# Earlier start of the first graph tile in phase 1, and a two-part drain of the last expert tile in phase 3

A Trainium2 kernel in raw Bass, reviewed for correctness before it was run.

## The reference

~~~python
import numpy as np
import jax
import jax.numpy as jnp
def _softmax(x, axis=-1):
    return jax.nn.softmax(x, axis=axis)
def _gelu(x):
    return jax.nn.gelu(x, approximate=True)
def _silu(x):
    return jax.nn.silu(x)
def _sigmoid(x):
    return jax.nn.sigmoid(x)
def _layernorm(x, axis=-1, eps=1e-05):
    m = jnp.mean(x, axis=axis, keepdims=True)
    v = jnp.var(x, axis=axis, keepdims=True)
    return (x - m) / jnp.sqrt(v + eps)
def _scatter_add(tgt, idx, src, axis=0):
    return tgt.at[idx].add(src)
def _segment_sum(src, seg, n):
    return jax.ops.segment_sum(src, seg, n)
kernel_name = 'mk_gps_d1_gnn_r8_09d5c0'
def setup_inputs(seed: int=0):
    np.random.seed(seed)
    _w = jnp.asarray
    def _rec_inputs():
        import jax
        import jax.numpy as jnp
        _gk = jax.random.key(seed)
        x = -0.0003713 + 1 * jax.random.normal(jax.random.fold_in(_gk, 1), (12500, 256), jnp.float32)
        src = jax.random.randint(jax.random.fold_in(_gk, 2), (200000,), 0, 12500, jnp.int32)
        dst = jnp.minimum((12500 * jax.random.uniform(jax.random.fold_in(_gk, 3), (200000,)) ** 2.0).astype(jnp.int32), 99999)
        _o = jnp.argsort(dst, stable=True)
        src = src[_o]
        dst = dst[_o]
        return (x, src, dst)
    x, src, dst = _rec_inputs()
    def _L0_gnn_setup():
        import jax, jax.numpy as jnp
        import numpy as np
        N, IN_CH, HEADS, OUT_CH, E = (6250, 256, 4, 64, 100000)
        key = jax.random.key(seed)
        k1, k2, k3, k4, k5 = jax.random.split(key, 5)
        x = jax.random.normal(k1, (N, IN_CH), dtype=jnp.float32)
        edge_index = jax.random.randint(k2, (2, E), 0, N, dtype=jnp.int64)
        bw = float(np.sqrt(6.0 / (IN_CH + HEADS * OUT_CH)))
        ba = float(np.sqrt(6.0 / (HEADS + OUT_CH)))
        weight = jax.random.uniform(k3, (IN_CH, HEADS * OUT_CH), jnp.float32, -bw, bw)
        attn_l = jax.random.uniform(k4, (HEADS, OUT_CH), jnp.float32, -ba, ba)
        attn_r = jax.random.uniform(k5, (HEADS, OUT_CH), jnp.float32, -ba, ba)
        return {'x': x, 'edge_index': edge_index, 'weight': weight, 'attn_l': attn_l, 'attn_r': attn_r}
    _L0_gnn_all = _L0_gnn_setup()
    _L0_gnn_in = {k: v for k, v in _L0_gnn_all.items() if k in ('weight', 'attn_l', 'attn_r')}
    del _L0_gnn_all
    def _L0_mix_setup():
        import jax, jax.numpy as jnp
        import numpy as np
        NUM_HEADS = 8
        key = jax.random.key(seed)
        ks = jax.random.split(key, 5)
        B, N, C = (8, 2048, 256)
        x = jax.random.normal(ks[0], (B, N, C), dtype=jnp.float32)
        Wq = jax.random.normal(ks[1], (C, C), dtype=jnp.float32) * 0.02
        Wkv = jax.random.normal(ks[2], (2 * C, C), dtype=jnp.float32) * 0.02
        Wproj = jax.random.normal(ks[3], (C, C), dtype=jnp.float32) * 0.02
        bproj = jnp.zeros((C,), dtype=jnp.float32)
        return {'x': x, 'Wq': Wq, 'Wkv': Wkv, 'Wproj': Wproj, 'bproj': bproj}
    _L0_mix_all = _L0_mix_setup()
    _L0_mix_in = {k: v for k, v in _L0_mix_all.items() if k in ('Wq', 'Wkv', 'Wproj', 'bproj')}
    del _L0_mix_all
    def _L0_ffn_setup():
        import math
        import jax, jax.numpy as jnp
        import numpy as np
        CAPACITY_FACTOR = 1.25
        key = jax.random.key(seed)
        ks = jax.random.split(key, 5)
        B, L, D, F, E = (8, 1024, 256, 1024, 8)
        h = jax.random.normal(ks[0], (B, L, D), dtype=jnp.float32)
        gate_w = jax.random.normal(ks[1], (D, E), dtype=jnp.float32) * 0.02
        gate_b = jnp.zeros((E,), dtype=jnp.float32)
        w1 = jax.random.normal(ks[2], (E, D, F), dtype=jnp.float32) * (1.0 / math.sqrt(D))
        b1 = jnp.zeros((E, F), dtype=jnp.float32)
        w2 = jax.random.normal(ks[3], (E, F, D), dtype=jnp.float32) * (1.0 / math.sqrt(F))
        b2 = jnp.zeros((E, D), dtype=jnp.float32)
        return {'h': h, 'gate_w': gate_w, 'gate_b': gate_b, 'w1': w1, 'b1': b1, 'w2': w2, 'b2': b2}
    _L0_ffn_all = _L0_ffn_setup()
    _L0_ffn_in = {k: v for k, v in _L0_ffn_all.items() if k in ('gate_w', 'gate_b', 'w1', 'b1', 'w2', 'b2')}
    del _L0_ffn_all
    return {'x': x, 'src': src, 'dst': dst, 'L0_gnn_weight': _L0_gnn_in['weight'], 'L0_gnn_attn_l': _L0_gnn_in['attn_l'], 'L0_gnn_attn_r': _L0_gnn_in['attn_r'], 'L0_mix_Wq': _L0_mix_in['Wq'], 'L0_mix_Wkv': _L0_mix_in['Wkv'], 'L0_mix_Wproj': _L0_mix_in['Wproj'], 'L0_mix_bproj': _L0_mix_in['bproj'], 'L0_ffn_gate_w': _L0_ffn_in['gate_w'], 'L0_ffn_gate_b': _L0_ffn_in['gate_b'], 'L0_ffn_w1': _L0_ffn_in['w1'], 'L0_ffn_b1': _L0_ffn_in['b1'], 'L0_ffn_w2': _L0_ffn_in['w2'], 'L0_ffn_b2': _L0_ffn_in['b2']}
def reference(x, src, dst, L0_gnn_weight, L0_gnn_attn_l, L0_gnn_attn_r, L0_mix_Wq, L0_mix_Wkv, L0_mix_Wproj, L0_mix_bproj, L0_ffn_gate_w, L0_ffn_gate_b, L0_ffn_w1, L0_ffn_b1, L0_ffn_w2, L0_ffn_b2):
    import jax
    import jax.numpy as jnp
    def _L0_gnn_ref(x, edge_index, weight, attn_l, attn_r):
        import jax, jax.numpy as jnp
        import numpy as np
        N, IN_CH, HEADS, OUT_CH, E = (6250, 256, 4, 64, 100000)
        heads, out_ch = attn_l.shape
        n = x.shape[0]
        xt = jnp.matmul(x, weight).reshape(-1, heads, out_ch)
        row, col = (edge_index[0], edge_index[1])
        alpha_l = jnp.einsum('ehd,hd->eh', xt[row], attn_l)
        alpha_r = jnp.einsum('ehd,hd->eh', xt[col], attn_r)
        alpha = jax.nn.softmax(jax.nn.leaky_relu(alpha_l + alpha_r, 0.01), axis=1)
        tmp = jnp.einsum('nh,nhd->nd', alpha[:n], xt[col[:n]])
        out = jnp.broadcast_to(tmp[:, None, :], (n, heads, out_ch))
        return out.reshape(n, heads * out_ch)
    def _L0_mix_ref(x, Wq, Wkv, Wproj, bproj):
        import jax, jax.numpy as jnp
        import numpy as np
        NUM_HEADS = 8
        B, N, C = x.shape
        h = NUM_HEADS
        d = C // h
        q = jnp.einsum('bnc,oc->bno', x, Wq).reshape(B, N, h, d).transpose(0, 2, 1, 3)
        kv = jnp.einsum('bnc,oc->bno', x, Wkv).reshape(B, N, 2, h, d)
        k = kv[:, :, 0].transpose(0, 2, 1, 3)
        v = kv[:, :, 1].transpose(0, 2, 1, 3)
        q = jax.nn.elu(q) + 1.0
        k = jax.nn.elu(k) + 1.0
        k_sum = k.sum(axis=2)
        D_inv = 1.0 / jnp.maximum(jnp.einsum('bhnd,bhd->bhn', q, k_sum), 1e-06)
        context = jnp.einsum('bhnd,bhne->bhde', k, v)
        attn = jnp.einsum('bhnd,bhde->bhne', q, context) * D_inv[..., None]
        out = attn.transpose(0, 2, 1, 3).reshape(B, N, C)
        out = jnp.einsum('bnc,oc->bno', out, Wproj) + bproj
        return out
    def _L0_ffn_ref(h, gate_w, gate_b, w1, b1, w2, b2):
        import math
        import jax, jax.numpy as jnp
        import numpy as np
        CAPACITY_FACTOR = 1.25
        B, L, D = h.shape
        E = gate_w.shape[1]
        T = B * L
        C = max(1, math.ceil(CAPACITY_FACTOR * T / E))
        x = h.reshape(T, D)
        logits = x @ gate_w + gate_b
        probs = jax.nn.softmax(logits, axis=-1)
        idx = jnp.argmax(probs, axis=-1)
        prb = jnp.take_along_axis(probs, idx[:, None], axis=1)[:, 0]
        one_hot = jax.nn.one_hot(idx, E, dtype=jnp.float32)
        pos = (jnp.cumsum(one_hot, axis=0) * one_hot).sum(-1).astype(jnp.int32) - 1
        kept = pos < C
        pos_safe = jnp.where(kept, pos, C)
        buf = jnp.zeros((E, C, D), dtype=h.dtype).at[idx, pos_safe].set(x, mode='drop')
        hmid = jax.nn.relu(jnp.einsum('ecd,edf->ecf', buf, w1) + b1[:, None, :])
        ybuf = jnp.einsum('ecf,efd->ecd', hmid, w2) + b2[:, None, :]
        pos_g = jnp.minimum(pos, C - 1)
        y_tok = ybuf[idx, pos_g] * (prb * kept)[:, None]
        y = y_tok.reshape(B, L, D)
        y = jnp.nan_to_num(y, nan=0.0, posinf=10000.0, neginf=-10000.0)
        return y
    edge_index = jnp.stack([src, dst])
    xn = _layernorm(x, axis=-1)
    x = x + _L0_gnn_ref(xn, edge_index, L0_gnn_weight, L0_gnn_attn_l, L0_gnn_attn_r) + _L0_mix_ref(xn[None], L0_mix_Wq, L0_mix_Wkv, L0_mix_Wproj, L0_mix_bproj)[0]
    x = x + _L0_ffn_ref(_layernorm(x, axis=-1)[None], L0_ffn_gate_w, L0_ffn_gate_b, L0_ffn_w1, L0_ffn_b1, L0_ffn_w2, L0_ffn_b2)[0]
    return x
_drawn_inputs = setup_inputs
def setup_inputs(seed=0):
    import zlib
    import numpy as np
    out = dict(_drawn_inputs(seed))
    spreads = {'L0_mix_bproj': (0.0, 0.1),
     'L0_ffn_gate_b': (0.0, 0.1),
     'L0_ffn_b1': (0.0, 0.734),
     'L0_ffn_b2': (0.0, 0.52)}
    factors = {'L0_mix_Wq': 8.0, 'L0_mix_Wkv': 8.0, 'L0_mix_Wproj': 8.0}
    for name, (base, spread) in spreads.items():
        noise = np.random.default_rng([zlib.crc32(name.encode()), seed]).standard_normal(out[name].shape)
        drawn = base * np.exp(spread * noise) if base else spread * noise
        out[name] = jnp.asarray(drawn.astype(out[name].dtype))
    for name, factor in factors.items():
        out[name] = (out[name] * factor).astype(out[name].dtype)
    return out
~~~

## The kernel before

This version passed the check below.

Parts that the change does not touch are left out, as marked.

~~~python
import math
from contextlib import ExitStack
import concourse.bass as bass
from concourse import mybir
ALU = mybir.AluOpType
ACT = mybir.ActivationFunctionType
F32 = mybir.dt.float32
F32R = mybir.dt.float32r
BF16 = mybir.dt.bfloat16
I32 = mybir.dt.int32
AX = mybir.AxisListType
P = 128
EPS = 1e-5
BIG = 1000000.0
ROUND = 12582912.0
def passed(eng, sem):
    eng.sem_inc(sem)
def split_dma(eng, out, in_, parts, sem):
    even = parts // 16 * 16
    eng.dma_start(out[0:even], in_[0:even]).then_inc(sem, 16)
    eng.dma_start(out[even:parts], in_[even:parts]).then_inc(sem, 16)
def over_tiles(eng, step, n):
# ... lines 23 to 28 left out
def gps_layer(nc, x, src, dst, gnn_w, attn_l, attn_r, wq, wkv, wproj, bproj,
              gate_w, gate_b, w1, b1, w2, b2, out):
    N, D = x.shape
    H, DH = attn_l.shape
    E, _, F = w1.shape
    QH = 8
    QD = D // QH
    KC = D // P
    T, J = 125, 4
    TS = T * J
    NS = N // TS
    assert NS * TS == N and NS % 2 == 1
    CAP = -(-5 * N // (4 * E))
    T3 = 124
    TS3 = T3 * J
    ST = -(-CAP // TS3)
    ROWS = ST * TS3
    NF = F // P
    HW = DH + E
    TW = H * HW + H
    XW = TW + H + E
    MW = D + E
    GW = D + 2
    table = nc.dram_tensor("graph_table", [N, TW], F32, kind="Internal").ap()
    table_l = nc.dram_tensor("alpha_l_table", [N, H], F32, kind="Internal").ap()
    NB = E * ROWS // T3
    base = ExitStack()
    def sb_in(stack, name, shape, dt=F32):
        return stack.enter_context(nc.sbuf_tensor(name, shape, dt))
    def ps_in(stack, name, shape):
        return stack.enter_context(nc.psum_tensor(name, shape, F32))
    def sem_in(stack, name):
        return stack.enter_context(nc.semaphore(name))
# ... lines 62 to 68 left out
    with base:
# ... lines 70 to 103 left out
        with ExitStack() as ph, nc.Block() as block:
# ... lines 105 to 228 left out
            @block.gpsimd
            def _(pool):
                nc.gpsimd.memset(ident[:, :], 0.0).then_inc(s_ident0, 1)
                pool.wait_ge(s_ident0, 1)
                nc.gpsimd.affine_select(out=ident[:, :], in_=ident[:, :], compare_op=ALU.not_equal, fill=1.0,
                                        base=0, pattern=[[-1, P]], channel_multiplier=1).then_inc(s_ident1, 1)
                nc.gpsimd.memset(whole, 1.0)
                nc.gpsimd.memset(g_pair, 0.0).then_inc(s_prep_set, 1)
                def rstd_of(s):
                    pool.wait_ge(s_aggr, J * (s + 1))
                    pool.wait_ge(s_xn_ready, s)
                    passed(pool, s_pool_passed)
                    nc.gpsimd.tensor_scalar(rstd[:, :], mv[:, :, 1], EPS, None, ALU.add).then_inc(s_var_ready, 1)
                    pool.wait_ge(s_var_ready, s + 1)
                    nc.gpsimd.tensor_tensor(rstd[:, :], rstd[:, :], mhalf[0:T, :], ALU.pow).then_inc(s_rstd_ready, 1)
                nc.gpsimd.memset(mhalf[:, :], -0.5).then_inc(s_mhalf_set, 1)
                pool.wait_ge(s_mhalf_set, 1)
                rstd_of(0)
                nc.gpsimd.memset(spread_at[:, :, :, :], 0.0)
# ... lines 248 to 255 left out
                rstd_of(1)
                pool.wait_ge(s_later_set, 1)
                nc.gpsimd.affine_select(out=ident_x[:, :], in_=ident_x[:, :], compare_op=ALU.not_equal, fill=1.0,
                                        base=0, pattern=[[-1, T]], channel_multiplier=1).then_inc(s_later_set, 1)
# ... lines 260 to 266 left out
                nc.gpsimd.iota(desc[:, :, :], [[0, J], [-1, E]], base=E, channel_multiplier=0,
                               allow_small_or_imprecise_dtypes=True)
                pool.wait_ge(s_later_set, 2)
                nc.gpsimd.affine_select(out=ident_x[:, :], in_=ident_x[:, :], compare_op=ALU.is_gt, fill=1.0,
                                        base=T, pattern=[[0, T]], channel_multiplier=-1)
# ... lines 272 to 280 left out
                nc.gpsimd.iota(base_b[:, :], [[0, J], [P * T3, E]], base=0, channel_multiplier=0,
                               allow_small_or_imprecise_dtypes=True)
                for j in range(J):
                    for c in range(KC):
                        at = spread_at[:, j, c, :].rearrange("p (h d) -> p h d", d=QD)
                        nc.gpsimd.affine_select(out=at, in_=at, compare_op=ALU.not_equal, fill=1.0,
                                                base=-(j * QH + c * (QH // KC)),
                                                pattern=[[-1, QH // KC], [0, QD]], channel_multiplier=1)
                with pool.Fori(3, NS) as s:
                    rstd_of(s)
            @block.scalar
            def _(act):
                def xn_high(s, par):
                    act.wait_ge(s_xn_ready, s + 1)
                    act.activation(xn_hi[:, par, :, 0:D], xn[:, :, :], ACT.Copy).then_inc(s_xnhi_ready, 1)
                act.wait_ge(s_const1, 1)
                xn_high(0, 0)
                for n, o in enumerate((wq_hi, wk_hi, wv_t, wp_t)):
                    act.wait_ge(s_w_t, n + 1)
                    act.activation(o[:, :, 0:D], psR[n][:, :].rearrange("p (c o) -> p c o", c=KC), ACT.Copy)\
                       .then_inc(s_wsplit, 1)
                act.wait_ge(s_prep_mm, 1)
                act.activation(wg_t, psG[1][:, :].rearrange("p (c o) -> p c o", c=KC), ACT.Copy).then_inc(s_wgt, 1)
                act.wait_ge(s_wa, 4)
                act.wait_ge(s_prep, 6)
                act.activation(wx_hi[:, :, :], wx_f[:, :, :], ACT.Copy).then_inc(s_wsplit, 1)
                def step(s, par, h, last):
                    act.wait_ge(s_t_done, s + 1)
                    for c in range(KC):
                        act.activation(xt_hi[:, c, :], psT[c][:, 0:TS], ACT.Copy).then_inc(s_hit_done, 1)
                    for c in range(KC):
                        act.wait_ge(s_q_mm, KC * s + c + 1)
                        act.wait_ge(s_q_done, KC * s)
                        act.activation(eq[:, c, :], psR[c][:, 0:TS], ACT.Exp).then_inc(s_eq_exp, 1)
                    for n in range(2):
                        act.wait_ge(s_k_mm, 2 * s + n + 1)
                        act.wait_ge(s_k_done, 2 * s)
                        act.activation(ek[:, n, :, :], psR[2 + n][0:T, :].rearrange("p (j o) -> p j o", j=2),
                                       ACT.Exp).then_inc(s_ek_exp, 1)
                    for n in range(2):
                        act.wait_ge(s_k_done, 2 * s + n + 1)
                        act.wait_ge(s_g_done, s)
                        act.activation(k_hi[:, 2 * n:2 * n + 2, :], kf[:, n, :, :], ACT.Copy).then_inc(s_khi_done, 1)
                    if not last:
                        act.wait_ge(s_g_done, s)
                        xn_high(s + 1, 1 - par)
                    for j in range(J):
                        act.wait_ge(s_xt_mm, J * s + j + 1)
                        if j == 0:
                            act.wait_ge(tab_out[par], 48 * h)
                            if not (isinstance(s, int) and s < 2):
                                act.wait_ge(s_xl_done, s - 1)
                        act.activation(tab_sb[:, par, j, :], psR[j][0:T, 0:XW], ACT.Copy).then_inc(s_tab_ready, 1)
                over_tiles(act, step, NS)
            @block.vector
            def _(dve):
# ... lines 337 to 350 left out
                def norm(s, par):
                    dve.wait_ge(s_rstd_ready, s + 1)
                    dve.wait_ge(s_t_done, s)
                    dve.wait_ge(s_xnhi_ready, s)
                    nc.vector.scalar_tensor_tensor(std1[:, par, :], mv[:, :, 1], EPS, rstd[:, :], ALU.add, ALU.mult)\
# ... lines 356 to 360 left out
                def xn_low(s, par):
                    dve.wait_ge(s_xnhi_ready, s + 1)
                    nc.vector.tensor_tensor(xn_lo[:, par, :, 0:D], xn[:, :, :],
                                            xn_hi[:, par, :, 0:D].bitcast(F32), ALU.subtract).then_inc(s_xnlo_ready, 1)
                def x_logits(s, par):
                    dve.wait_ge(s_std1, s + 1)
                    dve.wait_ge(s_tab_ready, J * (s + 1))
                    nc.vector.tensor_tensor(xl_all[:, bass.ds(s, 1), :, :].rearrange("p a j e -> p (a j) e"),
                                            tab_sb[:, par, :, TW + H:XW], wide(std1[:, par, :], E), ALU.mult)\
                      .then_inc(s_xl_done, 1)
                dve.wait_ge(s_ident1, 1)
                nc.vector.tensor_reduce(by_d, ident[:, :].rearrange("p (a d) -> p d a", d=DH), axis=AX.X, op=ALU.add)\
                  .then_inc(s_prep, 1)
                dve.wait_ge(s_prep, 1)
                nc.vector.tensor_copy(same_d.rearrange("p (a d) -> p a d", d=DH),
                                      by_d.rearrange("p (a d) -> p a d", a=1).broadcast_to([P, P // DH, DH]))\
                  .then_inc(s_prep, 1)
                stats(0, 0, 0)
                norm(0, 0)
                xn_low(0, 0)
                dve.wait_ge(s_w_in, 16 * 8)
                dve.wait_ge(s_prep_mm, 1)
                nc.vector.scalar_tensor_tensor(gwc[:, :, :], psG[0][:, 0:E].rearrange("p (a e) -> p a e", a=1)
                                               .broadcast_to([P, KC, E]), -1.0 / D, gate_in, ALU.mult, ALU.add)\
                  .then_inc(s_prep, 1)
                for c in range(KC):
                    ins = nc.vector.tensor_copy(wx_f[:, c, 0:H * HW].rearrange("p (h w) -> p h w", h=H)[:, :, 0:DH],
                                                wg_raw[:, c, :].rearrange("p (h d) -> p h d", h=H))
                dve.wait_ge(s_prep, 3)
                nc.vector.tensor_copy(wx_f[:, :, TW + H:XW], gwc[:, :, :])
                dve.wait_ge(s_prep_mm, 2)
                nc.vector.tensor_copy(wp_t[:, :, D:MW], psG[0][:, 2 * E:4 * E].rearrange("p (c e) -> p c e", c=KC))
                dve.wait_ge(s_prep_set, 1)
                for n in range(P // DH):
                    ins = nc.vector.tensor_copy(g_pair[n * DH:(n + 1) * DH, n * E:(n + 1) * E],
                                                psG[0][n * DH:(n + 1) * DH, E:2 * E])
                ins.then_inc(s_prep, 1)
                for n in range(2):
                    dve.wait_ge(s_wa, 2 * n)
                    nc.vector.tensor_tensor(wprod[:, :, :], wg_raw,
                                            attn_bc[:, n:n + 1, :].broadcast_to([P, KC, D]), ALU.mult).then_inc(s_wa, 1)
                    dve.wait_ge(s_wa, 2 * n + 1)
                    nc.vector.tensor_reduce(wx_f[:, :, H * HW + n * H:H * HW + (n + 1) * H],
                                            wprod[:, :, :].rearrange("p c (h d) -> p c h d", h=H),
                                            axis=AX.X, op=ALU.add).then_inc(s_wa, 1)
                dve.wait_ge(s_prep_mm, 3)
                for c in range(KC):
                    nc.vector.tensor_copy(wx_f[:, c, 0:H * HW].rearrange("p (h w) -> p h w", h=H)[:, :, DH:HW],
                                          psG[0][:, 32 + c * H * E:32 + (c + 1) * H * E].rearrange("p (h e) -> p h e", h=H))\
                      .then_inc(s_prep, 1)
                for n, (hi, lo) in enumerate(((wq_hi, wq_lo), (wk_hi, wk_lo))):
                    dve.wait_ge(s_wsplit, n + 1)
                    nc.vector.tensor_tensor(lo[:, :, :], psR[n][:, :].rearrange("p (c o) -> p c o", c=KC),
                                            hi[:, :, :].bitcast(F32), ALU.subtract).then_inc(s_wsplit_lo, 1)
                dve.wait_ge(s_wsplit, 5)
                nc.vector.tensor_tensor(wx_lo[:, :, :], wx_f[:, :, :], wx_hi[:, :, :].bitcast(F32),
                                        ALU.subtract).then_inc(s_wsplit_lo, 1)
                def step(s, par, h, last):
                    for c in range(KC):
                        dve.wait_ge(s_hit_done, KC * s + c + 1)
                        nc.vector.tensor_tensor(xt_lo[:, c, :], psT[c][:, 0:TS], xt_hi[:, c, :].bitcast(F32),
                                                ALU.subtract).then_inc(s_lot_done, 1)
                    if not (isinstance(s, int) and s == 0):
                        x_logits(s - 1, 1 - par)
                    if not last:
                        stats(s + 1, 1 - par, h + par)
                    for c in range(KC):
                        dve.wait_ge(s_eq_exp, KC * s + c + 1)
                        nc.vector.tensor_scalar(eq[:, c, :], eq[:, c, :], 1.0, None, ALU.min).then_inc(s_eq_min, 1)
                        dve.wait_ge(s_eq_min, KC * s + c + 1)
                        nc.vector.scalar_tensor_tensor(q_all[:, c, bass.ds(s * TS, TS)], psR[c][:, 0:TS], 1.0,
                                                       eq[:, c, :], ALU.add, ALU.max).then_inc(s_q_done, 1)
                    for n in range(2):
                        dve.wait_ge(s_ek_exp, 2 * s + n + 1)
                        nc.vector.tensor_scalar(ek[:, n, :, :], ek[:, n, :, :], 1.0, None, ALU.min).then_inc(s_ek_min, 1)
                        dve.wait_ge(s_ek_min, 2 * s + n + 1)
                        dve.wait_ge(s_khi_done, 2 * s)
                        dve.wait_ge(s_klo_done, 2 * s)
                        nc.vector.scalar_tensor_tensor(kf[:, n, :, :],
                                                       psR[2 + n][0:T, :].rearrange("p (j o) -> p j o", j=2), 1.0,
                                                       ek[:, n, :, :], ALU.add, ALU.max).then_inc(s_k_done, 1)
                    if not last:
                        norm(s + 1, 1 - par)
                    for n in range(2):
                        dve.wait_ge(s_khi_done, 2 * s + n + 1)
                        nc.vector.tensor_tensor(k_lo[:, 2 * n:2 * n + 2, :], kf[:, n, :, :],
                                                k_hi[:, 2 * n:2 * n + 2, :].bitcast(F32),
                                                ALU.subtract).then_inc(s_klo_done, 1)
                    if not last:
                        dve.wait_ge(s_g_done, s)
# ... lines 451 to 457 left out
            def _(pe):
                pe.wait_ge(s_ident1, 1)
                def transposes(s):
                    pe.wait_ge(s_xn_ready, s + 1)
                    pe.wait_ge(s_hit_done, KC * s)
                    pe.wait_ge(s_lot_done, KC * s)
                    for c in range(KC):
                        for j in range(J):
                            ins = nc.tensor.transpose(psT[c][:, j * T:(j + 1) * T], xn[:, j, c * P:(c + 1) * P],
                                                      ident[0:T, 0:T])
                    ins.then_inc(s_t_done, 1)
                transposes(0)
                pe.wait_ge(s_w_in, 16 * 8)
# ... lines 471 to 485 left out
                for c in range(KC):
                    nc.tensor.matmul(psG[0][:, E:2 * E], same_d, gwc[:, c, :], start=c == 0, stop=c == KC - 1)
                for ic in range(KC):
                    for oc in range(KC):
                        ins = nc.tensor.matmul(psG[0][:, (2 + ic) * E:(3 + ic) * E], wqkvp[:, 3, oc, ic * P:ic * P + P],
                                               gwc[:, oc, :], start=oc == 0, stop=oc == KC - 1)
                ins.then_inc(s_prep_mm, 1)
                pe.wait_ge(s_prep, 4)
                pe.wait_ge(s_wgt, 1)
                for ic in range(KC):
                    for oc in range(KC):
                        at = 32 + ic * H * E + oc * 2 * E
                        ins = nc.tensor.matmul(psG[0][:, at:at + 2 * E], wg_t[:, oc, ic * P:ic * P + P], g_pair,
                                               start=True, stop=True)
                ins.then_inc(s_prep_mm, 1)
                pe.wait_ge(s_wsplit, 5)
                pe.wait_ge(s_wsplit_lo, 3)
                def step(s, par, h, last):
                    first = isinstance(s, int) and s == 0
                    pe.wait_ge(s_hit_done, KC * (s + 1))
                    pe.wait_ge(s_lot_done, KC * (s + 1))
                    pe.wait_ge(s_tab_ready, J * s)
                    for c in range(KC):
                        n = 0
                        for wgt, xt in ((wq_hi, xt_hi), (wq_lo, xt_hi), (wq_hi, xt_lo)):
                            for kc in range(KC):
                                ins = nc.tensor.matmul(psR[c][:, 0:TS], wgt[:, kc, c * P:(c + 1) * P], xt[:, kc, :],
                                                       start=n == 0, stop=n == 3 * KC - 1)
                                n += 1
                        ins.then_inc(s_q_mm, 1)
                    for j in range(J):
                        n = 0
                        for xt, wgt in ((xt_hi, wk_hi), (xt_hi, wk_lo), (xt_lo, wk_hi)):
                            for kc in range(KC):
                                ins = nc.tensor.matmul(psR[2 + j // 2][0:T, (j % 2) * D:(j % 2 + 1) * D],
                                                       xt[:, kc, j * T:(j + 1) * T], wgt[:, kc, :],
                                                       start=n == 0, stop=n == 3 * KC - 1)
                                n += 1
                        if j % 2:
                            ins.then_inc(s_k_mm, 1)
                    for j in range(J):
                        if j < KC:
                            pe.wait_ge(s_q_done, KC * s + j + 1)
                        else:
                            pe.wait_ge(s_k_done, 2 * s + j - KC + 1)
                        n = 0
                        for xt, wgt in ((xt_hi, wx_hi), (xt_hi, wx_lo), (xt_lo, wx_hi)):
                            for kc in range(KC):
                                ins = nc.tensor.matmul(psR[j][0:T, 0:XW], xt[:, kc, j * T:(j + 1) * T], wgt[:, kc, :],
                                                       start=n == 0, stop=n == 3 * KC - 1)
                                n += 1
                        ins.then_inc(s_xt_mm, 1)
                    if not last:
                        transposes(s + 1)
                    pe.wait_ge(s_khi_done, 2 * (s + 1))
                    pe.wait_ge(s_klo_done, 2 * (s + 1))
# ... lines 542 to 551 left out
        with ExitStack() as ph, nc.Block() as block:
            def sb2(name, shape, dt=F32):
                return sb_in(ph, name, shape, dt)
            HJ = J * QH
# ... lines 556 to 656 left out
            NATT, NPR, NLG, NROUTE, NPLACE, NAWAY = 7, 3, 3, 11, 4, 9
# ... lines 658 to 704 left out
            @block.gpsimd
            def _(pool):
                def gather(s, par, n):
                    pool.wait_ge(idx_in[par], 16 * n)
                    passed(pool, s_pool_passed)
                    for n, (to, of) in enumerate(((gl, table_l), (gx, table))):
# ... lines 711 to 715 left out
                gather(1, 1, 1)
                pool.wait_ge(s_bg_done, 2)
                for s in range(2):
                    nc.gpsimd.tensor_copy(x_sb[0:T, s, :, D:MW], xl_all[:, s, :, :]).then_inc(s_xl, 1)
                def step(s, par, h, ahead):
                    if ahead > 1:
                        pool.wait_ge(s_pr, NPR * s + 1)
                        gather(s + 2, par, h + 2)
                over_steps(pool, step)
                pool.wait_ge(s_qp_done, KC * (NS - 3))
                nc.gpsimd.memset(q_all[0:T3, 0, KC * F + NF * D + E * D + P:KC * F + NF * D + E * D + P + ST * J * D], 0.0)
            @block.scalar
            def _(act):
                act.preload_act_table_set("natural_log_exp_and_others")
                for c in range(KC):
                    act.wait_ge(s_gt_mm, KC)
                    act.activation(gt_sb[:, c, :], psB[c][:, 0:D], ACT.Copy).then_inc(s_gt_sb_done, 1)
                def inverse_t(s):
                    act.wait_ge(s_inv_mm, s + 1)
                    act.wait_ge(s_b_mm, KC * s)
                    act.activation(inv_t[:, :], inv_at, ACT.Copy).then_inc(s_inv_t, 1)
                def q_copy(s):
                    act.wait_ge(s_d_mm, s)
                    act.activation(q_cur[:, :, :], q_all[:, :, bass.ds(s * TS, TS)], ACT.Copy).then_inc(s_q_cur, 1)
                def hots(s, j):
                    act.activation(at_row[:, j, :], away[:, j, 0:T3], ACT.Relu, bias=1.0, scale=-1.0)\
# ... lines 742 to 1105 left out
        with ExitStack() as ph, nc.Block() as block:
# ... lines 1107 to 1119 left out
            NG = E * ST
# ... lines 1121 to 1193 left out
            LAG = 3
# ... lines 1195 to 1207 left out
            def _(sp):
# ... lines 1209 to 1219 left out
                over_experts(sp, body)
                sp.wait_ge(sc[0], 16 * J * (NG // 2))
                sp.wait_ge(sc[1], 16 * J * (NG // 2))
            @block.gpsimd
            def _(pool):
                def gather(g, slot):
                    if isinstance(g, int) and g < ST:
                        at = row_at[:, J * g:J * (g + 1)]
                    else:
                        at = from_i[:, slot, :]
                        pool.wait_ge(s_o_ready, g - ST + 1)
                        nc.gpsimd.tensor_copy(at, row_at[:, bass.ds(J * g, J)]).then_inc(s_from, 1)
                        pool.wait_ge(s_from, g - ST + 1)
                        passed(pool, s_pool_passed)
                    for j in range(J):
                        pool.indirect_dma_start(out=xr[:, slot, j, :], out_offset=None, in_=out,
                                                in_offset=bass.IndirectOffsetOnAxis(ap=at[:, j:j + 1], axis=0),
                                                bounds_check=N - 1, oob_is_err=False).then_inc(xr_in[slot], 16)
                def scatter(n, par, used):
                    pool.wait_ge(sc[par], 16 * J * used)
                    nc.gpsimd.tensor_copy(to_i[:, par, :], row_at[:, bass.ds(J * (n - 1), J)]).then_inc(s_to, 1)
                    pool.wait_ge(s_to, n)
                    pool.wait_ge(s_o_ready, n)
                    passed(pool, s_pool_passed)
                    for j in range(J):
                        pool.indirect_dma_start(out=out, in_=o_sb[:, par, j, :], in_offset=None,
                                                out_offset=bass.IndirectOffsetOnAxis(ap=to_i[:, par, j:j + 1], axis=0),
                                                bounds_check=N - 1, oob_is_err=False).then_inc(sc[par], 16)
                for g in range(ST):
                    gather(g, g)
                def body(e, last):
                    for st in range(ST):
                        if not is_first(e, st):
                            scatter(ST * e + st, 1 - st % 2, e * (ST // 2) + (st - 1) // 2)
                            if not (last and st > 0):
                                gather(ST * e + st + ST - 1, (st - 1) % ST)
                over_experts(pool, body)
                scatter(NG, 1, NG // 2 - 1)
            @block.scalar
            def _(act):
                def split_w1(f, n):
                    loaded(act, n)
                    act.activation(w1_hi[:, :, f * P:(f + 1) * P], w1_raw[:, :, f * P:(f + 1) * P], ACT.Copy)\
                       .then_inc(s_w1hi, 1)
                def split_w2(f, n):
                    loaded(act, n)
                    act.activation(w2_hi[:, f, :], w2_raw[:, f, :], ACT.Copy).then_inc(s_w2hi, 1)
                def root(g):
                    act.wait_ge(s_aggr, J * (g + 1))
                    act.wait_ge(s_rstd_ready, g)
                    act.activation(std[:, :], mv[:, :, 1], ACT.Sqrt, bias=eps_c[0:T3, :]).then_inc(s_std_ready, 1)
                def normal(g, slot):
                    act.wait_ge(s_nmr_ready, g + 1)
                    act.wait_ge(s_t_done, g)
                    for j in range(J):
                        ins = act.activation(xn3[:, j, :], xr[:, slot, j, :], ACT.Identity, bias=nmr[:, j:j + 1],
                                             scale=rstd[:, j:j + 1])
                    ins.then_inc(s_xn_ready, 1)
                def high_t(g, par):
                    act.wait_ge(s_t_done, g + 1)
                    for c in range(KC):
                        act.activation(xt_hi[:, par, c, :], psX[c][:, 0:TS3], ACT.Copy).then_inc(s_hit, 1)
                act.wait_ge(s_eps_set, 1)
                for f in range(NF):
                    split_w1(f, 1)
                act.wait_ge(s_b1_t, 1)
                act.activation(b1_sb[:, :], psY[0][0][:, 0:E * NF], ACT.Copy).then_inc(s_b1_set, 1)
                root(0)
                normal(0, 0)
                high_t(0, 0)
                act.wait_ge(s_b1_set, 1)
                def times_prob(n, pair):
                    if pair == 0:
                        act.wait_ge(s_yp_done, n - 1)
                        act.wait_ge(s_limits_done, 2 * (n - 1))
                        act.wait_ge(s_fin_done, n - 1)
                    act.wait_ge(s_yb_done, 2 * (n - 1) + pair + 1)
                    for j in range(2 * pair, 2 * pair + 2):
                        ins = act.activation(ys[:, j, :], yb[:, j, :], ACT.Copy, scale=prob[:, bass.ds(J * (n - 1) + j, 1)])
                    ins.then_inc(s_ys_done, 1)
                def body(e, last):
                    for st in range(ST):
                        g, par = ST * e + st, st % 2
                        end = last and st == ST - 1
                        for f in range(NF):
# ... lines 1305 to 1309 left out
                            act.activation(h_hi[:, f % 4, :], psH[f % 2][:, 0:TS3], ACT.Relu,
                                           bias=b1_sb[:, bass.ds(e * NF + f, 1)]).then_inc(s_hhi_ready, 1)
                            act.activation(hf[:, f % 4, :], psH[f % 2][:, 0:TS3], ACT.Relu,
                                           bias=b1_sb[:, bass.ds(e * NF + f, 1)]).then_inc(s_hf_ready, 1)
                            if is_first(e, st):
                                split_w2(f, 1)
# ... lines 1316 to 1335 left out
            def _(dve):
                nc.vector.memset(eps_c[:, :], EPS).then_inc(s_eps_set, 1)
                def split_w1(f, n):
                    dve.wait_ge(s_w1hi, NF * (n - 1) + f + 1)
                    nc.vector.tensor_tensor(w1_lo[:, :, f * P:(f + 1) * P], w1_raw[:, :, f * P:(f + 1) * P],
                                            w1_hi[:, :, f * P:(f + 1) * P].bitcast(F32), ALU.subtract).then_inc(s_w1lo, 1)
                def split_w2(f, n):
                    dve.wait_ge(s_w2hi, NF * (n - 1) + f + 1)
                    nc.vector.tensor_tensor(w2_lo[:, f, :], w2_raw[:, f, :], w2_hi[:, f, :].bitcast(F32),
                                            ALU.subtract).then_inc(s_w2lo, 1)
                def stats(g, slot, n):
                    dve.wait_ge(xr_in[slot], 16 * J * n)
                    for j in range(J):
                        nc.vector.bn_stats(st6[:, j, :], xr[:, slot, j, :]).then_inc(s_stats, 1)
                    dve.wait_ge(s_xn_ready, g)
                    dve.wait_ge(s_stats, J * (g + 1))
# ... lines 1352 to 1360 left out
                def low_t(g, par):
                    for c in range(KC):
                        dve.wait_ge(s_hit, KC * g + c + 1)
                        nc.vector.tensor_tensor(xt_lo[:, par, c, :], psX[c][:, 0:TS3], xt_hi[:, par, c, :].bitcast(F32),
                                                ALU.subtract).then_inc(s_lot, 1)
                for f in range(NF):
                    split_w1(f, 1)
# ... lines 1368 to 1371 left out
                dve.wait_ge(s_b1_set, 1)
                def limits(n):
                    dve.wait_ge(s_ys_done, 2 * n)
                    nc.vector.tensor_scalar(top[:, :, :], ys[:, :, :], 1e4, 1e4, ALU.is_ge, ALU.mult)\
                      .then_inc(s_limits_done, 1)
                    nc.vector.tensor_scalar(bottom[:, :, :], ys[:, :, :], -1e4, 1e4, ALU.is_le, ALU.mult)\
                      .then_inc(s_limits_done, 1)
                def finite(n):
                    nc.vector.tensor_scalar(fin[:, :, :], ys[:, :, :], 0.0, 0.0, ALU.mult, ALU.is_equal)\
                      .then_inc(s_fin_done, 1)
                    dve.wait_ge(s_limits_done, 2 * n)
                    dve.wait_ge(s_o_ready, n - 1)
                    nc.vector.tensor_tensor(yc[:, :, :], top[:, :, :], bottom[:, :, :], ALU.subtract).then_inc(s_yz_done, 1)
                def keep_finite(n):
                    dve.wait_ge(s_yz_done, n)
                    dve.wait_ge(s_fin_done, n)
                    passed(dve, s_dve_passed)
                    nc.vector.copy_predicated(yc[:, :, :], fin[:, :, :], ys[:, :, :]).then_inc(s_yp_done, 1)
                def sums(n, par, slot, used):
                    dve.wait_ge(sc[par], 16 * J * used)
                    dve.wait_ge(s_yp_done, n)
                    nc.vector.tensor_tensor(o_sb[:, par, :, :], yc[:, :, :], xr[:, slot, :, :], ALU.add)\
                      .then_inc(s_o_ready, 1)
                def with_bias(n, par, e):
                    dve.wait_ge(s_ys_done, 2 * (n - 1))
                    dve.wait_ge(s_w2_mm, NF * n)
                    for pair in range(2):
                        nc.vector.tensor_tensor(yb[:, 2 * pair:2 * pair + 2, :],
                                                psY[par][pair][0:T3, :].rearrange("p (j d) -> p j d", j=2),
                                                b2_bc[:, bass.ds(e, 1), :].broadcast_to([T3, 2, D]),
                                                ALU.add).then_inc(s_yb_done, 1)
                def body(e, last):
                    for st in range(ST):
# ... lines 1405 to 1407 left out
                        for f in range(NF):
# ... lines 1409 to 1414 left out
                            nc.vector.tensor_tensor(h_lo[:, f % 4, :], hf[:, f % 4, :], h_hi[:, f % 4, :].bitcast(F32),
                                                    ALU.subtract).then_inc(s_hlo_ready, 1)
                            if is_first(e, st):
                                split_w2(f, 1)
# ... lines 1419 to 1425 left out
                                finite(g)
                            if f == 6 and not end:
                                low_t(g + 1, 1 - par)
                            if f == 6 and after:
                                keep_finite(g)
                            if f == 7 and after:
                                sums(g, 1 - par, (st - 1) % ST, e * (ST // 2) + (st - 1) // 2)
                            if st == ST - 1 and not last:
                                split_w1(f, e + 2)
                                if f >= LAG:
                                    split_w2(f - LAG, e + 2)
                            if st == 0 and f < LAG and not is_first(e, 0):
                                split_w2(NF - LAG + f, e + 1)
                over_experts(dve, body)
                with_bias(NG, 1, E - 1)
                limits(NG)
                finite(NG)
                keep_finite(NG)
                sums(NG, 1, ST - 1, NG // 2 - 1)
            @block.tensor
            def _(pe):
                def transposes(g):
                    pe.wait_ge(s_xn_ready, g + 1)
                    pe.wait_ge(s_hit, KC * g)
                    pe.wait_ge(s_lot, KC * g)
                    for c in range(KC):
                        for j in range(J):
                            ins = nc.tensor.transpose(psX[c][:, j * T3:(j + 1) * T3], xn3[:, j, c * P:(c + 1) * P],
                                                      ident[0:T3, 0:T3])
                    ins.then_inc(s_t_done, 1)
                pe.wait_ge(s_first_in, 80)
                nc.tensor.transpose(psY[0][0][:, 0:E * NF], b1_rows[:, :], ident[0:E * NF, 0:E * NF]).then_inc(s_b1_t, 1)
                transposes(0)
                pe.wait_ge(s_b1_set, 1)
# ... lines 1460 to 1505 left out
_INS = ["x", "src", "dst", "L0_gnn_weight", "L0_gnn_attn_l", "L0_gnn_attn_r", "L0_mix_Wq", "L0_mix_Wkv",
        "L0_mix_Wproj", "L0_mix_bproj", "L0_ffn_gate_w", "L0_ffn_gate_b", "L0_ffn_w1", "L0_ffn_b1",
        "L0_ffn_w2", "L0_ffn_b2"]
def kernel(**inputs):
# ... lines 1510 to 1515 left out
    for name in _INS:
        a = _np.ascontiguousarray(inputs[name])
        arrays[f"in_{name}"] = a
        args.append(nc.dram_tensor(f"in_{name}", a.shape, _mybir.dt.from_np(a.dtype), kind="ExternalInput").ap())
    out = nc.dram_tensor("out_0", arrays["in_x"].shape, _mybir.dt.float32, kind="ExternalOutput").ap()
# ... lines 1521 to 1524 left out
~~~

## The change

The change shortens both ends of the kernel. In phase 1 the first tile's transposed activations, and the low halves of the query and key weights, are split while weight preparation still runs. The first tile's matmuls then wait only for the operands and banks each group uses. In phase 3 the last expert tile goes through clamping, the finite test, the residual sum and the scatter in two halves, so that the first half's output DMAs overlap the second half's vector work.

~~~diff
--- before.py
+++ after.py
@@ -292,10 +292,15 @@
             def _(act):
                 def xn_high(s, par):
                     act.wait_ge(s_xn_ready, s + 1)
                     act.activation(xn_hi[:, par, :, 0:D], xn[:, :, :], ACT.Copy).then_inc(s_xnhi_ready, 1)
+                def xt_high(s):
+                    act.wait_ge(s_t_done, s + 1)
+                    for c in range(KC):
+                        act.activation(xt_hi[:, c, :], psT[c][:, 0:TS], ACT.Copy).then_inc(s_hit_done, 1)
                 act.wait_ge(s_const1, 1)
                 xn_high(0, 0)
+                xt_high(0)
                 for n, o in enumerate((wq_hi, wk_hi, wv_t, wp_t)):
                     act.wait_ge(s_w_t, n + 1)
                     act.activation(o[:, :, 0:D], psR[n][:, :].rearrange("p (c o) -> p c o", c=KC), ACT.Copy)\
                        .then_inc(s_wsplit, 1)
@@ -304,11 +309,10 @@
                 act.wait_ge(s_wa, 4)
                 act.wait_ge(s_prep, 6)
                 act.activation(wx_hi[:, :, :], wx_f[:, :, :], ACT.Copy).then_inc(s_wsplit, 1)
                 def step(s, par, h, last):
-                    act.wait_ge(s_t_done, s + 1)
-                    for c in range(KC):
-                        act.activation(xt_hi[:, c, :], psT[c][:, 0:TS], ACT.Copy).then_inc(s_hit_done, 1)
+                    if not (isinstance(s, int) and s == 0):
+                        xt_high(s)
                     for c in range(KC):
                         act.wait_ge(s_q_mm, KC * s + c + 1)
                         act.wait_ge(s_q_done, KC * s)
                         act.activation(eq[:, c, :], psR[c][:, 0:TS], ACT.Exp).then_inc(s_eq_exp, 1)
@@ -374,11 +378,21 @@
                 dve.wait_ge(s_prep, 1)
                 nc.vector.tensor_copy(same_d.rearrange("p (a d) -> p a d", d=DH),
                                       by_d.rearrange("p (a d) -> p a d", a=1).broadcast_to([P, P // DH, DH]))\
                   .then_inc(s_prep, 1)
+                def xt_low(s):
+                    for c in range(KC):
+                        dve.wait_ge(s_hit_done, KC * s + c + 1)
+                        nc.vector.tensor_tensor(xt_lo[:, c, :], psT[c][:, 0:TS], xt_hi[:, c, :].bitcast(F32),
+                                                ALU.subtract).then_inc(s_lot_done, 1)
                 stats(0, 0, 0)
                 norm(0, 0)
                 xn_low(0, 0)
+                xt_low(0)
+                for n, (hi, lo) in enumerate(((wq_hi, wq_lo), (wk_hi, wk_lo))):
+                    dve.wait_ge(s_wsplit, n + 1)
+                    nc.vector.tensor_tensor(lo[:, :, :], psR[n][:, :].rearrange("p (c o) -> p c o", c=KC),
+                                            hi[:, :, :].bitcast(F32), ALU.subtract).then_inc(s_wsplit_lo, 1)
                 dve.wait_ge(s_w_in, 16 * 8)
                 dve.wait_ge(s_prep_mm, 1)
                 nc.vector.scalar_tensor_tensor(gwc[:, :, :], psG[0][:, 0:E].rearrange("p (a e) -> p a e", a=1)
                                                .broadcast_to([P, KC, E]), -1.0 / D, gate_in, ALU.mult, ALU.add)\
@@ -407,21 +421,14 @@
                 for c in range(KC):
                     nc.vector.tensor_copy(wx_f[:, c, 0:H * HW].rearrange("p (h w) -> p h w", h=H)[:, :, DH:HW],
                                           psG[0][:, 32 + c * H * E:32 + (c + 1) * H * E].rearrange("p (h e) -> p h e", h=H))\
                       .then_inc(s_prep, 1)
-                for n, (hi, lo) in enumerate(((wq_hi, wq_lo), (wk_hi, wk_lo))):
-                    dve.wait_ge(s_wsplit, n + 1)
-                    nc.vector.tensor_tensor(lo[:, :, :], psR[n][:, :].rearrange("p (c o) -> p c o", c=KC),
-                                            hi[:, :, :].bitcast(F32), ALU.subtract).then_inc(s_wsplit_lo, 1)
                 dve.wait_ge(s_wsplit, 5)
                 nc.vector.tensor_tensor(wx_lo[:, :, :], wx_f[:, :, :], wx_hi[:, :, :].bitcast(F32),
                                         ALU.subtract).then_inc(s_wsplit_lo, 1)
                 def step(s, par, h, last):
-                    for c in range(KC):
-                        dve.wait_ge(s_hit_done, KC * s + c + 1)
-                        nc.vector.tensor_tensor(xt_lo[:, c, :], psT[c][:, 0:TS], xt_hi[:, c, :].bitcast(F32),
-                                                ALU.subtract).then_inc(s_lot_done, 1)
                     if not (isinstance(s, int) and s == 0):
+                        xt_low(s)
                         x_logits(s - 1, 1 - par)
                     if not last:
                         stats(s + 1, 1 - par, h + par)
                     for c in range(KC):
@@ -497,23 +504,26 @@
                         at = 32 + ic * H * E + oc * 2 * E
                         ins = nc.tensor.matmul(psG[0][:, at:at + 2 * E], wg_t[:, oc, ic * P:ic * P + P], g_pair,
                                                start=True, stop=True)
                 ins.then_inc(s_prep_mm, 1)
-                pe.wait_ge(s_wsplit, 5)
-                pe.wait_ge(s_wsplit_lo, 3)
                 def step(s, par, h, last):
                     first = isinstance(s, int) and s == 0
                     pe.wait_ge(s_hit_done, KC * (s + 1))
                     pe.wait_ge(s_lot_done, KC * (s + 1))
                     pe.wait_ge(s_tab_ready, J * s)
+                    if first:
+                        pe.wait_ge(s_wsplit, 2)
+                        pe.wait_ge(s_wsplit_lo, 2)
                     for c in range(KC):
                         n = 0
                         for wgt, xt in ((wq_hi, xt_hi), (wq_lo, xt_hi), (wq_hi, xt_lo)):
                             for kc in range(KC):
                                 ins = nc.tensor.matmul(psR[c][:, 0:TS], wgt[:, kc, c * P:(c + 1) * P], xt[:, kc, :],
                                                        start=n == 0, stop=n == 3 * KC - 1)
                                 n += 1
                         ins.then_inc(s_q_mm, 1)
+                    if first:
+                        pe.wait_ge(s_wsplit, 4)
                     for j in range(J):
                         n = 0
                         for xt, wgt in ((xt_hi, wk_hi), (xt_hi, wk_lo), (xt_lo, wk_hi)):
                             for kc in range(KC):
@@ -522,8 +532,11 @@
                                                        start=n == 0, stop=n == 3 * KC - 1)
                                 n += 1
                         if j % 2:
                             ins.then_inc(s_k_mm, 1)
+                    if first:
+                        pe.wait_ge(s_wsplit, 5)
+                        pe.wait_ge(s_wsplit_lo, 3)
                     for j in range(J):
                         if j < KC:
                             pe.wait_ge(s_q_done, KC * s + j + 1)
                         else:
@@ -1253,9 +1266,17 @@
                             scatter(ST * e + st, 1 - st % 2, e * (ST // 2) + (st - 1) // 2)
                             if not (last and st > 0):
                                 gather(ST * e + st + ST - 1, (st - 1) % ST)
                 over_experts(pool, body)
-                scatter(NG, 1, NG // 2 - 1)
+                nc.gpsimd.tensor_copy(to_i[:, 1, :], row_at[:, J * (NG - 1):J * NG]).then_inc(s_to, 1)
+                pool.wait_ge(s_to, NG)
+                for pair in range(2):
+                    pool.wait_ge(s_o_ready, NG + pair)
+                    passed(pool, s_pool_passed)
+                    for j in range(2 * pair, 2 * pair + 2):
+                        pool.indirect_dma_start(out=out, in_=o_sb[:, 1, j, :], in_offset=None,
+                                                out_offset=bass.IndirectOffsetOnAxis(ap=to_i[:, 1, j:j + 1], axis=0),
+                                                bounds_check=N - 1, oob_is_err=False).then_inc(sc[1], 16)
             @block.scalar
             def _(act):
                 def split_w1(f, n):
                     loaded(act, n)
@@ -1437,12 +1458,29 @@
                             if st == 0 and f < LAG and not is_first(e, 0):
                                 split_w2(NF - LAG + f, e + 1)
                 over_experts(dve, body)
                 with_bias(NG, 1, E - 1)
-                limits(NG)
-                finite(NG)
-                keep_finite(NG)
-                sums(NG, 1, ST - 1, NG // 2 - 1)
+                dve.wait_ge(sc[1], 16 * J * (NG // 2 - 1))
+                for pair in range(2):
+                    half = slice(2 * pair, 2 * pair + 2)
+                    dve.wait_ge(s_ys_done, 2 * (NG - 1) + pair + 1)
+                    nc.vector.tensor_scalar(top[:, half, :], ys[:, half, :], 1e4, 1e4, ALU.is_ge, ALU.mult)\
+                      .then_inc(s_limits_done, 1)
+                    nc.vector.tensor_scalar(bottom[:, half, :], ys[:, half, :], -1e4, 1e4, ALU.is_le, ALU.mult)\
+                      .then_inc(s_limits_done, 1)
+                    nc.vector.tensor_scalar(fin[:, half, :], ys[:, half, :], 0.0, 0.0, ALU.mult, ALU.is_equal)\
+                      .then_inc(s_fin_done, 1)
+                    dve.wait_ge(s_limits_done, 2 * (NG + pair))
+                    dve.wait_ge(s_o_ready, NG - 1)
+                    nc.vector.tensor_tensor(yc[:, half, :], top[:, half, :], bottom[:, half, :], ALU.subtract)\
+                      .then_inc(s_yz_done, 1)
+                    dve.wait_ge(s_yz_done, NG + pair)
+                    dve.wait_ge(s_fin_done, NG + pair)
+                    passed(dve, s_dve_passed)
+                    nc.vector.copy_predicated(yc[:, half, :], fin[:, half, :], ys[:, half, :]).then_inc(s_yp_done, 1)
+                    dve.wait_ge(s_yp_done, NG + pair)
+                    nc.vector.tensor_tensor(o_sb[:, 1, half, :], yc[:, half, :], xr[:, ST - 1, half, :], ALU.add)\
+                      .then_inc(s_o_ready, 1)
             @block.tensor
             def _(pe):
                 def transposes(g):
                     pe.wait_ge(s_xn_ready, g + 1)
~~~

## The check

The check is the build for the chip, then a run in the instruction-level simulator with its race detector on. The run must end, and the outputs must be finite and agree with the reference within bounds. The ways it can end:

A. it passes
B. a data race: two accesses to the same memory (SBUF, PSUM or DRAM) that nothing orders, a PSUM bank conflict among them
C. a semaphore race: a wait that different increments can meet, or an increment or clear that is not ordered with a wait and can change what the wait sees
D. deadlock or hang: instructions wait on each other for ever, whether the build finds the cycle, the simulator stops, or the run times out
E. NaN or inf turns up in an output or on the way
F. wrong values: finite, but they differ from the reference by more than the check allows
G. a read of memory that was never written or still holds another tile's data, or an access out of bounds
H. the build refuses the kernel: no space, an operand or instruction that the hardware rules do not allow, or a check of the builder such as low-precision accumulation
I. the chip stops the program with an error

## The review, before the run

**Phase 1 counts.** `xt_high(0)` and `xt_low(0)` leave `step` under the test `isinstance(s, int) and s == 0`, which the code already used. `s_hit_done` and `s_lot_done` therefore still rise by KC per tile. PE issues `transposes(0)` before the weight work, and `xt_high` waits `s_t_done` at `s + 1`. `psT` had to survive the preparation in the old order too, so nothing there overwrites it.

**Phase 1 PSUM reuse.**
- The q matmuls overwrite `psR[0]` and `psR[1]`. Their readers are ACT (`s_wsplit` 1, 2) and DVE (`s_wsplit_lo` 1, 2), and both waits stand at 2.
- The k matmuls overwrite `psR[2]` and `psR[3]`, which ACT reads for `wv_t` and `wp_t`. `pe.wait_ge(s_wsplit, 4)` covers them.
- The x matmuls wait for 5 and 3, so `wx_hi` and `wx_lo` exist.
- Later `psG` use is also behind `s_wsplit` 5. ACT reaches 5 only after `s_prep` 6, when DVE has finished its `psG` reads.

**Phase 1 cycles.** DVE now waits `s_wsplit` 1 and 2 before producing `gwc`. ACT needs `s_w_t` for that. If PE transposed the weights only after waiting for `gwc`, this would deadlock. Those PE lines are omitted, but transposing first is the natural order and matches ACT's order of waits.

**Phase 1 aliases.** `same_d`, `whole`, `g_pair` and `wg_t` are used as views, and their backing memory is not shown. An overlap with `xt_hi`, `xt_lo`, `wq_lo` or `wk_lo` would break now. The tensors read back through `.bitcast(F32)` make such an overlap less likely, though not impossible.

**Phase 3 vector tail.** With CAP 1954 and TS3 496, ST is 4 and NG is 32.
- `s_limits_done` enters at 62 and is awaited at 64 and 66.
- `s_yz_done`, `s_fin_done` and `s_yp_done` enter at 31 and are awaited at 32 and 33.
- `s_o_ready` enters at 31, and Pool awaits 32 and 33.
- `s_ys_done` 63 means ACT has passed its waits on the previous tile's `s_yp_done`, so `top`, `bottom` and `fin` are free.
- The halves are disjoint in `ys`, `yc` and `o_sb`.
- `sc[1]` gains 4 × 16 and ends at 1024, which is what SP waits for.
- The DVE wait for `sc[1]` at 960 precedes any increment from tile 32, so it is not ambiguous. It protects `o_sb[:, 1]`.

**Phase 3 Pool tail, the least trusted place.** The old `scatter` began with `pool.wait_ge(sc[par], 16 * J * used)`. For tile 32 this was `sc[1]` at 960. The inlined version omits it and starts with `nc.gpsimd.tensor_copy(to_i[:, 1, :], ...)`.

Scatter 30 was the last to use `to_i[:, 1, :]`, as the index operand of four asynchronous indirect DMAs. Pool must know those DMAs have finished before it overwrites the indices. The waits Pool has passed by then do not show it:
- Scatter 31 waits `sc[0]` at 960, which covers the odd tiles up to 29.
- It also waits `s_o_ready` 31. DVE had then waited `sc[1]` only to 14 × 64 = 896, which covers tile 28.
- The last expert's only gather comes at `st` 0, before scatter 30.
- DVE's new wait for 960 reaches Pool only through `s_o_ready` 32, and Pool waits for that after the copy.

Nothing therefore orders the completion of scatter 30 with this write. `o_sb` is protected, but `to_i` is not. The DMAs will have ended long before in time, so values would probably be right. A detector working on ordering should still report the pair.

The doubt is the model of the index read. If it counts as done by Pool during descriptor generation, the later wait on `s_to` 31 orders it and the change passes. The Trainium skill's DMA page says the ordering available to an author is the completion semaphore. The old wait had no other buffer to protect, since Pool does not write `o_sb`.

**Other checks.** The static slice `row_at[:, J * (NG - 1):J * NG]` ends at 128, equal to NB. `s_to` reaches 32. Arithmetic and dtypes are unchanged.

A 0.37, B 0.50, C 0.03, D 0.04, E 0.01, F 0.02, G 0.01, H 0.01, I 0.01

Forecast: B

## The result

The version failed with a data race.

~~~text
RaceCondition: Single-core race (core 0)
WRITE(to_i) without proper synchronization with prior op READ(to_i) that updates s_sc1 to 912, but this WRITE only waited on s_sc1 >= 896.
Prior Instruction I-4659 :  PL DMACopy out=[dt.float32@out_0_set:[[256, 12500], [1, 256]]] in=[dt.float32@q_all_set+19520:[[25000, 124], [1, 256]], dt.int32@to_i_set+4:[[8, 124], [1, 1]], R[Pool_val_12499_4657]] queue=qPoolDynamic mode=Copy oob_is_err=False cce_op=AluOpType.bypass single_packet=False ant_dge_precooked=False  update:S[s_sc1]+=16
Current Instruction I-4686 :  PL TensorCopy out=[dt.int32@to_i_set+4:[[8, 124], [1, 4]]] in=[dt.int32@row_at_set+124:[[128, 124], [1, 4]]]  update:S[s_to]++1
~~~

## The repair

A later version passed the same check. Against the failing version:

~~~diff
--- before.py
+++ after.py
@@ -1261,18 +1261,19 @@
                 for g in range(ST):
                     gather(g, g)
                 def body(e, last):
                     for st in range(ST):
                         if not is_first(e, st):
                             scatter(ST * e + st, 1 - st % 2, e * (ST // 2) + (st - 1) // 2)
                             if not (last and st > 0):
                                 gather(ST * e + st + ST - 1, (st - 1) % ST)
                 over_experts(pool, body)
+                pool.wait_ge(sc[1], 16 * J * (NG // 2 - 1))
                 nc.gpsimd.tensor_copy(to_i[:, 1, :], row_at[:, J * (NG - 1):J * NG]).then_inc(s_to, 1)
                 pool.wait_ge(s_to, NG)
                 for pair in range(2):
                     pool.wait_ge(s_o_ready, NG + pair)
                     passed(pool, s_pool_passed)
                     for j in range(2 * pair, 2 * pair + 2):
                         pool.indirect_dma_start(out=out, in_=o_sb[:, 1, j, :], in_offset=None,
                                                 out_offset=bass.IndirectOffsetOnAxis(ap=to_i[:, 1, j:j + 1], axis=0),
                                                 bounds_check=N - 1, oob_is_err=False).then_inc(sc[1], 16)
~~~

## Why

The fault is in the Pool tail of phase 3. The change replaced the call `scatter(NG, 1, NG // 2 - 1)` with inlined code. The function began with `pool.wait_ge(sc[par], 16 * J * used)`; the inlined code begins with `nc.gpsimd.tensor_copy(to_i[:, 1, :], row_at[:, J * (NG - 1):J * NG]).then_inc(s_to, 1)`. The wait was lost.

That wait protected `to_i`. Each scatter copies four columns of row numbers into one slot of `to_i`. It then issues four indirect DMAs that use those columns as `out_offset`, and each DMA adds 16 to `sc[par]`. To this detector, the slot may be written again only after those DMAs have completed.

**The counts.** N = 12500 and E = 8 give CAP 1954, ST 4 and NG 32. Inside the loop `par` is `1 - st % 2`, so scatters 2, 4, …, 30 use slot 1. That is 15 scatters of 64, so `sc[1]` reaches 960 when all are done.

Scatter 30 has e = 7 and st = 2. Its `used` is 7 × 2 + 0 = 14, so it waits for 14 × 64 = 896. Its four DMAs then take `sc[1]` to 912, 928, 944 and 960.

Scatter 31 waits on `sc[0]`, not on `sc[1]`. Its `s_o_ready` wait at 31 brings no more, because DVE had itself waited on `sc[1]` only to 896 by then. Pool next reaches the inlined copy. The old call would have waited there for 15 × 64 = 960.

**The message matches.** The prior read updates `s_sc1` to 912, so it is the first of scatter 30's four DMAs. It reads `to_i_set+4`, the first column of slot 1. The current instruction writes four columns from the same offset. Its source, `row_at_set+124`, is J × (NG − 1) = 124. The 896 is the wait that opened scatter 30.

Two lines could look like cover but are not. DVE's new `dve.wait_ge(sc[1], 16 * J * (NG // 2 - 1))` does wait for 960, but it reaches Pool only through `pool.wait_ge(s_o_ready, NG + pair)`, which stands after the copy. `passed(pool, s_pool_passed)` only increments a semaphore.

**The repair** is one line, `pool.wait_ge(sc[1], 16 * J * (NG // 2 - 1))`, placed before the copy. At that point the only increments issued on `sc[1]` are the 960 from the 15 earlier scatters, so reaching 960 means all of them have completed. This restores the ordering and is a cure, not a way to quiet the check. It cannot block for ever, since every DMA it waits for has already been issued.

It also keeps the split into halves. DVE waits for the same 960 before it produces the first half, so Pool's first output DMA could not start earlier anyway.

Moving the copy below the first `s_o_ready` wait might also order it through DVE. That was not run.

The repair touches nothing else. The phase 1 reordering and the halved DVE tail are in the version that passed, so under this check they are sound. The tool stopped at one pair. The other three DMAs of scatter 30 fall under the same count, but no message shows them.

## On a chip

This is not settled. The Trainium skill's DMA page says Q7 cores generate SWDGE descriptors in software, but not when an indirect DMA reads its indices; if that is done by the time scatter 31's copy signals `s_to`, the overwrite is harmless. If any index read is still outstanding when the copy overwrites the slot, the code implies that rows of tile 30 could be sent to tile 32's row numbers, giving wrong output without an error.

## The review in hindsight

The review forecast B and named the line. The deciding step was to compare the inlined tail with the function it replaced: "The inlined version omits it and starts with `nc.gpsimd.tensor_copy(to_i[:, 1, :], ...)`." It then asked which buffer the lost wait had protected, and went through waits that Pool had passed before the copy. It counted 896 against the 960 needed; the tool printed the same 896.

It also saw that DVE's new wait for 960 protects `o_sb` but reaches Pool too late for `to_i`: "`o_sb` is protected, but `to_i` is not."

Two smaller points remain. It took the 896 from DVE's wait carried by `s_o_ready`, although Pool's own wait at the start of scatter 30 gives the same number directly. It also left 0.37 on a pass, because the index read might count as finished during descriptor generation. The message settles that for this detector: the read of `to_i` belongs to the DMA and ends with its increment of `s_sc1`.

## What to carry to other kernels

When a helper call is replaced by an inlined, specialised copy, list every wait in the helper and name the buffer each one protects before dropping any. Treat the index tile of an indirect DMA as a source that stays in use until the DMA's completion semaphore arrives, as this detector does, and give an overwrite of it the same wait as an overwrite of the data. A wait on another engine helps only if its signal is awaited before the write: here the right count stood on DVE, but Pool awaited its signal after the copy.
